# A change to a kernel

A Trainium2 kernel in Tile. Each change is traced through the code before it is run; then its result is given, and at the end why.

## The reference

~~~python
import numpy as np
import jax
import jax.numpy as jnp
def _softmax(x, axis=-1):
    return jax.nn.softmax(x, axis=axis)
def _gelu(x):
    return jax.nn.gelu(x, approximate=True)
def _silu(x):
    return jax.nn.silu(x)
def _sigmoid(x):
    return jax.nn.sigmoid(x)
def _layernorm(x, axis=-1, eps=1e-05):
    m = jnp.mean(x, axis=axis, keepdims=True)
    v = jnp.var(x, axis=axis, keepdims=True)
    return (x - m) / jnp.sqrt(v + eps)
def _scatter_add(tgt, idx, src, axis=0):
    return tgt.at[idx].add(src)
def _segment_sum(src, seg, n):
    return jax.ops.segment_sum(src, seg, n)
kernel_name = 'mk_gnn_preln_d1_gnn_r8_4bba0d'
def setup_inputs(seed: int=0):
    np.random.seed(seed)
    _w = jnp.asarray
    def _rec_inputs():
        import jax
        import jax.numpy as jnp
        _gk = jax.random.key(seed)
        x = -0.000202 + 1 * jax.random.normal(jax.random.fold_in(_gk, 1), (12500, 128), jnp.float32)
        src = jax.random.randint(jax.random.fold_in(_gk, 2), (400000,), 0, 12500, jnp.int32)
        dst = jnp.minimum((12500 * jax.random.uniform(jax.random.fold_in(_gk, 3), (400000,)) ** 2.0).astype(jnp.int32), 99999)
        _o = jnp.argsort(dst, stable=True)
        src = src[_o]
        dst = dst[_o]
        edge_attr_20 = jax.random.uniform(jax.random.fold_in(_gk, 12), (400000, 20), jnp.float32, 0.0, 1)
        edge_weight = jax.random.uniform(jax.random.fold_in(_gk, 13), (400000,), jnp.float32, 0.0, 0.999998)
        return (x, src, dst, edge_attr_20, edge_weight)
    x, src, dst, edge_attr_20, edge_weight = _rec_inputs()
    def _L0_gnn_setup():
        import jax, jax.numpy as jnp
        import numpy as np
        from jax.scipy.special import erf
        N_NODES = 6250
        N_EDGES = 100000
        N_BASIS = 128
        N_RBF = 20
        N_FILT = 128
        def smu(x, alpha=0.01, mu=2.5):
            return ((1 + alpha) * x + (1 - alpha) * x * erf(mu * (1 - alpha) * x)) / 2
        key = jax.random.key(seed)
        ks = jax.random.split(key, 16)
        x = jax.random.normal(ks[0], (N_NODES, N_BASIS), dtype=jnp.float32)
        f_ij = jax.random.uniform(ks[1], (N_EDGES, N_RBF), dtype=jnp.float32)
        rcut_ij = jax.random.uniform(ks[2], (N_EDGES,), dtype=jnp.float32)
        idx_i = jnp.sort(jax.random.randint(ks[3], (N_EDGES,), 0, N_NODES))
        idx_j = jax.random.randint(ks[4], (N_EDGES,), 0, N_NODES)
        s = lambda n: 1.0 / np.sqrt(n)
        W_in2f = jax.random.normal(ks[5], (N_FILT, N_BASIS), dtype=jnp.float32) * s(N_BASIS)
        W_f1 = jax.random.normal(ks[6], (N_FILT, N_RBF), dtype=jnp.float32) * s(N_RBF)
        b_f1 = jnp.zeros((N_FILT,), jnp.float32)
        W_f2 = jax.random.normal(ks[7], (N_FILT, N_FILT), dtype=jnp.float32) * s(N_FILT)
        b_f2 = jnp.zeros((N_FILT,), jnp.float32)
        W_o1 = jax.random.normal(ks[8], (N_BASIS, N_FILT), dtype=jnp.float32) * s(N_FILT)
        b_o1 = jnp.zeros((N_BASIS,), jnp.float32)
        W_o2 = jax.random.normal(ks[9], (N_BASIS, N_BASIS), dtype=jnp.float32) * s(N_BASIS)
        b_o2 = jnp.zeros((N_BASIS,), jnp.float32)
        return dict(x=x, f_ij=f_ij, rcut_ij=rcut_ij, idx_i=idx_i, idx_j=idx_j, W_in2f=W_in2f, W_f1=W_f1, b_f1=b_f1, W_f2=W_f2, b_f2=b_f2, W_o1=W_o1, b_o1=b_o1, W_o2=W_o2, b_o2=b_o2)
    _L0_gnn_all = _L0_gnn_setup()
    _L0_gnn_in = {k: v for k, v in _L0_gnn_all.items() if k in ('W_in2f', 'W_f1', 'b_f1', 'W_f2', 'b_f2', 'W_o1', 'b_o1', 'W_o2', 'b_o2')}
    del _L0_gnn_all
    return {'x': x, 'src': src, 'dst': dst, 'edge_attr_20': edge_attr_20, 'edge_weight': edge_weight, 'L0_gnn_W_in2f': _L0_gnn_in['W_in2f'], 'L0_gnn_W_f1': _L0_gnn_in['W_f1'], 'L0_gnn_b_f1': _L0_gnn_in['b_f1'], 'L0_gnn_W_f2': _L0_gnn_in['W_f2'], 'L0_gnn_b_f2': _L0_gnn_in['b_f2'], 'L0_gnn_W_o1': _L0_gnn_in['W_o1'], 'L0_gnn_b_o1': _L0_gnn_in['b_o1'], 'L0_gnn_W_o2': _L0_gnn_in['W_o2'], 'L0_gnn_b_o2': _L0_gnn_in['b_o2']}
def reference(x, src, dst, edge_attr_20, edge_weight, L0_gnn_W_in2f, L0_gnn_W_f1, L0_gnn_b_f1, L0_gnn_W_f2, L0_gnn_b_f2, L0_gnn_W_o1, L0_gnn_b_o1, L0_gnn_W_o2, L0_gnn_b_o2):
    import jax
    import jax.numpy as jnp
    def _L0_gnn_ref(x, f_ij, rcut_ij, idx_i, idx_j, W_in2f, W_f1, b_f1, W_f2, b_f2, W_o1, b_o1, W_o2, b_o2):
        import jax, jax.numpy as jnp
        import numpy as np
        from jax.scipy.special import erf
        N_NODES = 6250
        N_EDGES = 100000
        N_BASIS = 128
        N_RBF = 20
        N_FILT = 128
        def smu(x, alpha=0.01, mu=2.5):
            return ((1 + alpha) * x + (1 - alpha) * x * erf(mu * (1 - alpha) * x)) / 2
        h = x @ W_in2f.T
        Wij = smu(f_ij @ W_f1.T + b_f1) @ W_f2.T + b_f2
        Wij = Wij * rcut_ij[:, None]
        x_ij = h[idx_j] * Wij
        agg = jax.ops.segment_sum(x_ij, idx_i, num_segments=h.shape[0])
        out = smu(agg @ W_o1.T + b_o1) @ W_o2.T + b_o2
        return out
    h = jnp.maximum(_layernorm(x, axis=-1), 0.0)
    x = x + _L0_gnn_ref(h, edge_attr_20, edge_weight, src, dst, L0_gnn_W_in2f, L0_gnn_W_f1, L0_gnn_b_f1, L0_gnn_W_f2, L0_gnn_b_f2, L0_gnn_W_o1, L0_gnn_b_o1, L0_gnn_W_o2, L0_gnn_b_o2)
    return x
_drawn_inputs = setup_inputs
def setup_inputs(seed=0):
    import zlib
    import numpy as np
    out = dict(_drawn_inputs(seed))
    spreads = {'L0_gnn_b_f1': (0.0, 0.1),
     'L0_gnn_b_f2': (0.0, 0.1),
     'L0_gnn_b_o1': (0.0, 0.1),
     'L0_gnn_b_o2': (0.0, 0.1)}
    factors = {}
    for name, (base, spread) in spreads.items():
        noise = np.random.default_rng([zlib.crc32(name.encode()), seed]).standard_normal(out[name].shape)
        drawn = base * np.exp(spread * noise) if base else spread * noise
        out[name] = jnp.asarray(drawn.astype(out[name].dtype))
    for name, factor in factors.items():
        out[name] = (out[name] * factor).astype(out[name].dtype)
    return out
~~~

## The kernel

This version passes the check below. Parts that the changes do not touch are left out, as marked.

~~~python
import math
from contextlib import ExitStack
import concourse.bass as bass
import concourse.tile as tile
from concourse import mybir
from concourse._compat import with_exitstack
from concourse.masks import make_identity
F32 = mybir.dt.float32
BF = mybir.dt.bfloat16
I32 = mybir.dt.int32
F16 = mybir.dt.float16
U8 = mybir.dt.uint8
# ... lines 13 to 16 left out
PSUM = bass.MemoryType.PSUM
P = 128
EPS = 1e-5
ALPHA, MU = 0.01, 2.5
ZS = MU * (1.0 - ALPHA) * math.sqrt(2.0)
GC = (1.0 - ALPHA) / ZS
LIN = ALPHA / GC
SUP = 8
# ... lines 25 to 35 stand in the diff
SIGMA = 4.6
ROW = P + 1
BIG = 2047.0
ZP = 128
ROUND = 12582912.0
NOBIN_ROW = float(1 << 17)
# ... lines 42 to 61 left out
):
    nc = tc.nc
    N, D = x.shape
    R, E = f_t.shape
    NT = E // P
# ... lines 67 to 73 left out
    sups = chunks(NT, SUP)
    NS = len(sups)
    PER = SUP // GRP
    NG = (NT + GRP - 1) // GRP
# ... lines 78 to 85 left out
    EPOCHS = len(eps_of)
    CAP, ZMIN = [], []
    for a, n in eps_of:
        last_groups = UNPAIRED / (SUP // GRP)
        paired = n - last_groups if 0 < len(CAP) < len(eps_of) - 1 else 0
        if not CAP:
            paired = max(0, n - last_groups - FIRST_PAIRED / (SUP // GRP))
        late_one = len(CAP) >= len(eps_of) - SENT_LAST
        every = LATE_OF[1] / LATE_OF[0] if late_one else EVERY[len(CAP)]
        if late_one and paired:
            paired = n - LATE_FREE / (SUP // GRP)
        mean = (n + WIDER * paired / every) * SUP * P * P / N
        dev = SIGMA * math.sqrt((n + 2 * WIDER * paired / every) * SUP * P * P / N)
        CAP.append(math.ceil((mean + dev) / P) * P)
        ZMIN.append(max(0, math.floor((n * SUP * P * P / N - dev) / ZP) * ZP) if len(ZMIN) < BUFS else 0)
# ... lines 101 to 104 left out
    assert all(NB * c + P + max(CAP) + 2 * int(BIG) < NOBIN_ROW and c < BIG - 1 for c in CAP)
    const = ctx.enter_context(tc.tile_pool(name="const", bufs=1))
    dram = ctx.enter_context(tc.tile_pool(name="dram", bufs=1, space=bass.MemoryType.DRAM))
    HEAD = 4
    h_dram = dram.tile([N + P, 3 * D], BF, name="h_dram")
# ... lines 110 to 116 stand in the diff
    tab = dram.tile([N + P, D], F32, name="tab")
    NEWS = 20
    BATCH = 6
    STACK = 6 * R
    w_parts = dram.tile([2 * (STACK + 3), P], BF, name="w_parts")
    f_parts = dram.tile([STACK * (NS - NEWS), SUP * P], BF, name="f_parts")
# ... lines 123 to 132 left out
    def rows_in_thirds():
        nc.vector.tensor_scalar(prow, pcol, float(WIN), -float(WIN), op0=ALU.is_ge, op1=ALU.mult)
        nc.vector.tensor_add(prow, prow, pcol)
        nc.vector.tensor_scalar(late, pcol, float(2 * WIN), -float(WIN), op0=ALU.is_ge, op1=ALU.mult)
        nc.vector.tensor_add(prow, prow, late)
        nc.vector.tensor_scalar(nrow, prow, -1.0, None, op0=ALU.mult)
# ... lines 139 to 148 left out
    def early_constants():
# ... lines 150 to 152 left out
        nc.vector.tensor_scalar(lift, ident, BIG, None, op0=ALU.mult)
        nc.vector.scalar_tensor_tensor(tri, irow, pcol, lift, op0=ALU.is_gt, op1=ALU.add)
        nc.vector.tensor_scalar(pneg, pcol, -1.0, None, op0=ALU.mult)
        nc.vector.memset(bad, 0.0)
# ... lines 157 to 159 left out
    bad = const.tile([P, 5 + 2 * EPOCHS], F32, name="bad")
    lh = const.tile([P, 2, NC], F32, name="lh")
    EARLY = eps_of[-SENT_LAST][0]
    kept_tile = EARLY * SUP
    ix_kept = const.tile([P, NT - kept_tile], I32, name="ix_kept")
    kept_rows = dram.tile([P, NT - kept_tile, ROW], F32, name="kept_rows")
    assert NB <= 256
    hi_w, lo_w = [const.tile([P, -(-NT // 4) * 4], U8, name=name) for name in ("hi_b", "lo_b")]
    hi_b, lo_b = hi_w[:, 0:NT], lo_w[:, 0:NT]
# ... lines 169 to 177 left out
    mark = const.tile([P, GRP], F32, name="mark")
# ... lines 179 to 184 left out
    shift = const.tile([P, 1], F32, name="shift")
# ... lines 186 to 217 left out
    def rows_of_h(b, n, xn, xt, left, hs, psum):
# ... lines 219 to 222 left out
        def normed():
            for j in range(n):
                nc.scalar.activation(xn[:, j], x_sb[:, b + j, :], AF.Identity, scale=rstd[:, b + j:b + j + 1],
                                     bias=down[:, b + j:b + j + 1])
# ... lines 227 to 239 left out
        def first_copy():
            nc.scalar.activation(hs[:, :n, 0, :], kept[0][:, :n], AF.Copy)
        def first_rest():
            nc.vector.tensor_sub(left[:, :n], kept[0][:, :n], hs[:, :n, 0, :])
        def second_copy():
            nc.scalar.activation(hs[:, :n, 1, :], left[:, :n], AF.Copy)
# ... lines 246 to 251 left out
        def written():
            for to in (h_dram, h_head)[:1 + (b < HEAD)]:
                nc.sync.dma_start(to[b * P:(b + n) * P, :].rearrange("(b p) d -> p b d", p=P),
                                  hs[:, :n].rearrange("p n k d -> p n (k d)"))
        kept = [None]
# ... lines 257 to 274 left out
    def half(unit, po, ge):
        w = width(unit)
        nc.tensor.matmul(po[:, :w], w_o1, agg[:, unit[0] * P:unit[0] * P + w], start=True, stop=True)
        nc.scalar.activation(ge[:, :w], po[:, :w], AF.Gelu, scale=ZS / LIN, bias=bz)
    def bent(unit, po, ge, sm):
        w = width(unit)
        nc.vector.tensor_add(sm[:, :w], po[:, :w], ge[:, :w])
# ... lines 282 to 285 left out
    def stored(unit, py, xr, ys, queue):
        b, n, rows = unit
        nc.vector.tensor_add(ys[:rows, :n], py[:rows, :n], xr[:rows, :n, :])
        if rows == P:
            queue.dma_start(bin_rows(out, b, n), ys[:, :n])
        else:
            queue.dma_start(out[b * P:N, :], ys[:rows, 0])
# ... lines 293 to 299 stand in the diff
        marks = ps1.tile([P, GRP * P], F32, name="irow_ps")
        irow_ps = marks[:, 0:P]
        bins_ps = marks[:, (GRP - 1) * P:(GRP - 1) * P + NB // 2]
        mark_at = (0, P, 2 * P, P)
        NF = 3
        fbufs = [ld.tile([P, SUP * P], F32, name=f"f{i}", bufs=1) for i in range(NF)]
        def fill(i, engine):
            engine.memset(fbufs[i], 1.0)
        FEW = 10 * SUP
        def parts_tile():
            return edge.tile([P, GRP, 3, D], BF, name="hs")
# ... lines 311 to 313 left out
        def bank(name):
            banks.append(banks.pop(0))
            return ps1.tile([P, GRP, P], F32, name=banks[-1])
        def whole_bins(to, sf, si):
            nc.vector.tensor_copy(sf, si)
            rounded(to, sf, si.bitcast(F32))
        def rounded(to, sf, between):
            nc.vector.tensor_scalar(between, sf, 1.0 / P, -(P - 1) / (2.0 * P), op0=ALU.mult, op1=ALU.add)
            nc.vector.tensor_scalar(between, between, ROUND, None, op0=ALU.add)
            nc.vector.tensor_scalar(to, between, -ROUND, None, op0=ALU.add)
        def head_of(c, bank=bank):
            a, n = c * CH, min(CH, NT - c * CH)
            s0, m = a // GRP, (n + GRP - 1) // GRP
            rw = rowp.tile([P, ROWS, ROW], F32, name="rw").rearrange("p q r -> p (q r)")
# ... lines 328 to 332 left out
            kept = [None]
# ... lines 334 to 346 left out
            def spread():
                pb = kept[0] = bank("pb")
# ... lines 349 to 405 left out
        nc.scalar.activation(irow_ps, irow, AF.Copy)
# ... lines 407 to 409 left out
        nc.gpsimd.dma_start(h_dram[NB * P:N + P, :], zero[:N + P - NB * P, 0:3 * D // 2].bitcast(BF))
# ... lines 411 to 429 left out
        groups = [(t0 + a, g) for t0, nt in sups for a, g in chunks(nt, GRP)]
        flow, rest_of = [], list(range(EARLY, NS))
        start, gap = eps_of[1][0], (eps_of[5][0] - eps_of[1][0]) // (NS - EARLY)
        for s in range(EARLY):
            flow.append(s)
            if s >= start and (s - start) % gap == gap - 1 and rest_of:
                flow.append(rest_of.pop(0))
        flow += rest_of
        place_of = {s: i for i, s in enumerate(flow)}
        seq = [s * PER + i for s in flow for i in range(PER) if s * PER + i < NG]
        def at(p):
            return seq[p] if p < len(seq) else NG
# ... lines 442 to 446 left out
        paired, host, wanting, since_pair = {}, {}, [], 0
        ends_of = [(a + n) * PER - 1 for a, n in eps_of]
        for p, g in enumerate(seq):
            if g // PER >= EARLY:
                continue
# ... lines 452 to 458 stand in the diff
            elif wanting and p >= wanting[0][0] + 5:
                host[g] = wanting.pop(0)[1]
                assert k == epoch[host[g] // PER]
        assert not wanting
        LATE_END = eps_of[-1][0] * PER - 1
        late_pairs = [g for g in range(EARLY * PER + 2, LATE_END - 3) if (g - EARLY * PER) % LATE_OF[1] >= LATE_OF[1] - LATE_OF[0]]
        pair_no = {g: i for i, g in enumerate(list(paired) + late_pairs)}
# ... lines 466 to 471 left out
        assert len(late_pairs) * GRP <= NB
        late_keys = mv.rearrange("p b s -> p (b s)")[:, NB:NB + len(late_pairs) * GRP].rearrange("p (g j) -> p g j", j=GRP)
        so_end = const.tile([P, NB], F16, name="so_end")
        def load(s):
            if s >= NS:
                return
            t0, nt = sups[s]
            e0, n = t0 * P, nt * P
            if place_of[s] >= NEWS:
                i = place_of[s] - NEWS
                whole = fbufs[(NEWS + i // 2) % NF].bitcast(BF)
                if i % 2 == 0 and i < 2 * NF:
                    nc.vector.memset(whole[96:P, :], 1.0)
                fb = whole[:, i % 2 * SUP * P:(i % 2 + 1) * SUP * P]
# ... lines 486 to 496 left out
        def targets(s):
            t0, nt = sups[s]
            e0, n = t0 * P, nt * P
            rb = ld.tile([P, SUP * P], U8, name="rbc", bufs=3)
            nc.sync.dma_start(rb[:, :n], rel_dram[:, e0:e0 + n].to_broadcast([P, n]))
            loaded[s] += (rb,)
            if s < FEW // SUP:
# ... lines 504 to 506 left out
        def window(s):
            hw = ld.tile([P, PER, D], BF, name="hw")
# ... lines 509 to 515 left out
        def pick_part(g):
# ... lines 517 to 520 left out
                onehot[s] = edge.tile([P, SUP * P], BF, name="oh", bufs=3)
            o, n = i * GRP * P, groups[g][1] * P
            oh = onehot[s][:, o:o + n]
# ... lines 524 to 539 left out
        def double(s, engine):
# ... lines 541 to 543 left out
            to = doubled[s] = cnt.tile([P, SUP, 2], F16, name="ed")
# ... lines 545 to 562 left out
            return cnt.tile([P, GRP * P], F32, name="hic", bufs=2)
        def places_of_counts(g, n):
            kept = s_of(g) >= EARLY
# ... lines 566 to 617 left out
        def count(g):
# ... lines 619 to 641 left out
            if g + 1 == BY:
# ... lines 643 to 646 left out
                nc.vector.tensor_scalar(bad[:, 3:4], mm[:, 0:1], float(ZMIN[0]), None, op0=ALU.is_gt)
            if (g + 1 in first or g + 1 == NG) and g != LATE_END:
                limits_of(epoch[g // PER], after)
        def limits_of(k, after):
# ... lines 651 to 656 left out
                nc.vector.tensor_scalar(bad[:, i:i + 1], mm[:, 0:1], float(CAP[k]), None, op0=ALU.is_gt)
                nc.vector.tensor_scalar(bad[:, i + 1:i + 2], mm[:, 1:2], float(ZMIN[k]), None, op0=ALU.is_lt)
        def read(g):
            if g >= NG:
                return
            n = groups[g][1] + (g in host)
            pc, sl = counts.pop(g)
            nc.vector.tensor_reduce(sl[:, :n], pc[:, :n], op=ALU.max, axis=AX.X)
            slots[g] = sl
        def number(g):
# ... lines 667 to 669 left out
            t0, hic = begins[k]
            if s_of(g) < EARLY:
                ix = cnt.tile([P, GRP + 1], I32, name="ix", bufs=12)
            else:
                ix = ix_kept[:, t - kept_tile:t - kept_tile + n]
            sl = slots.pop(g)
            taken[g] = ix
            if g in pair_no:
                key = cnt.tile([P, GRP], F32, name="key") if g in paired else late_keys[:, late_pairs.index(g)]
                nc.vector.scalar_tensor_tensor(key, sl[:, :n], BIG + CAP[k] - 2, hic[:, t - t0:t - t0 + n],
                                               op0=ALU.min, op1=ALU.add)
                keys_of[g] = key
                if g not in paired:
                    nc.scalar.activation(ix[:, :2], key[:, :2], AF.Copy)
                return
            nc.vector.scalar_tensor_tensor(ix[:, :n], sl[:, :n], BIG + CAP[k] - 1, hic[:, t - t0:t - t0 + n],
                                           op0=ALU.min, op1=ALU.add)
# ... lines 687 to 693 stand in the diff
                nc.tensor.transpose(kt[:, j * P:(j + 1) * P], keys_of[g][:, j:j + 1].to_broadcast([P, P]), ident)
            matched[g] = kt
        def match(g):
            kt, key = matched[g], keys_of.pop(g)
            pp = edge.tile([P, 6 * P], F32, name="mt", bufs=2)
            for i in range(2):
                nc.vector.scalar_tensor_tensor(pp[:, i * 2 * P:(i + 1) * 2 * P].rearrange("p (j e) -> p j e", j=2),
                                               kt[:, :2 * P].rearrange("p (j e) -> p j e", j=2), key[:, 2 + i:3 + i],
                                               onesb.unsqueeze(1).to_broadcast([P, 2, P]),
                                               op0=ALU.is_equal, op1=ALU.mult, accum_out=met_of(g, i))
            matched[g] = (kt, pp)
        def rank_left(g):
            kt = matched[g][0]
# ... lines 707 to 709 left out
        def place_left(g):
            kt, pp = matched[g]
            at_ = cnt.tile([P, 2], F32, name="at")
            nc.vector.tensor_tensor(at_, spot, kt[:, 2 * P:2 * P + 2], op=ALU.subtract)
            nc.vector.tensor_tensor(pp[:, 4 * P:].rearrange("p (j e) -> p j e", j=2),
                                    irow_ps.unsqueeze(1).to_broadcast([P, 2, P]),
                                    at_.unsqueeze(2).to_broadcast([P, 2, P]), op=ALU.is_equal)
        left_at = {}
        def number_left(g):
# ... lines 719 to 731 stand in the diff
        def late_left(g):
            i = late_pairs.index(g) % LATE_LEFTS
            if len(late_lefts) <= i // 3:
                late_lefts.append(edge.tile([P, GRP * P], F32, name="ge"))
            o = i % 3 * (ROW + 1)
            return late_lefts[i // 3][:, o:o + ROW + 1]
        LATE_LEFTS = 6
        def take_pairs(g):
            po, ms, k = matched.pop(g), mixed[g], epoch[s_of(g)]
            lt = cnt.tile([P, ROW + 1], F32, name="lt", bufs=6) if g in paired else late_left(g)
# ... lines 742 to 748 stand in the diff
        def new(g):
            return place_of[s_of(g)] >= NEWS
        def by_edge(g):
            return new(g) and s_of(g) < EARLY
        def hide(g):
# ... lines 754 to 758 left out
            pu_names.append(pu_names.pop(0))
            nc.tensor.matmul(pu[:, :n], w1s if new(g) else w_f1, loaded[g // PER][0][:, o:o + n], start=True, stop=True)
            units_of[g] = pu
        def bend(g):
# ... lines 763 to 765 left out
            ge = edge.tile([P, GRP * P], F32, name="ge")
            nc.scalar.activation(ge[:, :n], units_of[g][:, :n], AF.Gelu, scale=ZS)
            hidden[g] = ge
        def smooth(g):
            if g >= NG:
                return
            if new(g):
                units_of.pop(g)
                return
            n = groups[g][1] * P
            sm = edge.tile([P, GRP * P], F32, name="sm", bufs=3)
            nc.vector.scalar_tensor_tensor(sm[:, :n], units_of.pop(g)[:, :n], LIN, hidden[g][:, :n],
                                           op0=ALU.mult, op1=ALU.add)
            hidden[g] = sm
        rows_of = {}
        def gather(g):
# ... lines 782 to 785 left out
            oh, hw = onehot[g // PER], loaded[g // PER][2]
            ph = ps1.tile([P, GRP * P], F32, name="ph")
            if by_edge(g):
                for j in range(groups[g][1]):
                    a = o + j * P
                    nc.tensor.matmul(ph[:, j * P:(j + 1) * P], oh[:3 * WIN, a:a + P], hw[:3 * WIN, g % PER, :],
# ... lines 792 to 794 left out
            if g // PER < FEW // SUP:
                for q in range(3):
                    nc.tensor.matmul(ph[:, :n], hw[:, q * D:(q + 1) * D], oh[:, o:o + n], start=(q == 0), stop=(q == 2))
            else:
                nc.tensor.matmul(ph[:, :n], hw[:3 * WIN, g % PER, :], oh[:3 * WIN, o:o + n], start=True, stop=True)
            rows_of[g] = ph
        def take(g):
# ... lines 802 to 804 left out
            hg = edge.tile([P, GRP * P], F32, name="hg")
            if by_edge(g):
                t = groups[g][0]
                for j in range(groups[g][1]):
                    nc.scalar.activation(hg[:, j * P:(j + 1) * P], rows_of[g][:, j * P:(j + 1) * P], AF.Copy,
                                         scale=w_sb[:, t + j:t + j + 1])
                rows_of[g] = hg
                return
            nc.scalar.activation(hg[:, :n], rows_of[g][:, :n], AF.Copy)
            rows_of[g] = hg
        pws = {}
        def weigh(g):
# ... lines 817 to 819 left out
            pw = ps1.tile([P, GRP * P], F32, name="pw")
            pws[g] = pw
            if not new(g):
                nc.tensor.matmul(pw[:, :n], w_f2, hidden.pop(g)[:, :n], start=True, stop=True)
                return
            ge, fb, o = hidden.pop(g), loaded[g // PER][0], g % PER * GRP * P
            if not by_edge(g):
                nc.tensor.matmul(pw[:, :n], w_f2, ge[:, :n], start=True, stop=False)
                nc.tensor.matmul(pw[:, :n], wls, fb[:, o:o + n], start=False, stop=True)
                return
            for a in range(0, n, P):
                nc.tensor.matmul(pw[:, a:a + P], ge[:, a:a + P], w_f2, start=(a == 0), stop=False, skip_group_check=True)
            for a in range(0, n, P):
# ... lines 833 to 863 stand in the diff
                mixed[g] = ms
                return
            mt = edge.tile([P, 6 * P], F32, name="mt", bufs=2)[:, :GRP * P]
            if new(g):
                nc.vector.tensor_tensor(mt[:, :n], pws.pop(g)[:, :n], rows_of.pop(g)[:, :n], op=ALU.mult)
                mixed[g] = mt
                return
            nc.vector.scalar_tensor_tensor(mt[:, :n], pws.pop(g)[:, :n], b2, rows_of.pop(g)[:, :n],
                                           op0=ALU.add, op1=ALU.mult)
            mixed[g] = mt
        def turn(g):
# ... lines 875 to 878 left out
            mt = mixed.pop(g)
            for j in range(n):
                if s_of(g) < EARLY:
                    nc.tensor.transpose(pt[:, j, :], mt[:, j * P:(j + 1) * P], ident)
                else:
                    nc.tensor.matmul(pt[:, j, :], mt[:, j * P:(j + 1) * P], w_o1, start=True, stop=True)
            mixed[g] = pt
        def send(g):
            if by_edge(g):
# ... lines 888 to 894 stand in the diff
                nc.scalar.activation(ms[:, j, 0:P], pt[:, j], AF.Copy, scale=w_sb[:, t + j:t + j + 1])
            if s_of(g) >= EARLY:
                nc.scalar.dma_start(kept_rows[:, t - kept_tile:t - kept_tile + n, :], ms[:, :n, :])
                return
            scatter(g, ms)
        def places_in(g, ms):
            t, n = groups[g]
            m = epoch[s_of(g)] // BUFS
            if m:
                nc.scalar.activation(ms[:, :n, P], lo_b[:, t:t + n], AF.Identity, bias=mark[:, m:m + 1])
            else:
                nc.scalar.activation(ms[:, :n, P], lo_b[:, t:t + n], AF.Copy)
        def scatter(g, ms):
# ... lines 908 to 919 stand in the diff
                k = epoch[g // PER]
                i = nc.gpsimd.indirect_dma_start(
                    out=(wide if g in host or g in pair_no else bufs)[k][:, :],
                    out_offset=bass.IndirectOffsetOnAxis(ap=ix, axis=0), in_=rows, in_offset=None)
                apart(i, f"slots{k}", f"slots{k}")
                if g < BY:
                    apart(i, "cleared", "filled")
# ... lines 927 to 934 left out
        def behind(k, c, n):
            i = order_of[k].index(c) + n
            return order_of[k][i] if i < len(order_of[k]) else None
        def fetch(k, c):
# ... lines 939 to 942 left out
            rw = rowp.tile([P, ROWS, ROW], F32, name="rw")
# ... lines 944 to 986 left out
        def fold():
            dst = plain.pop(0)
            w = dst.shape[1]
            po = ps1.tile([P, GRP * P], F32, name=("pu", "ph")[len(folded) % 2])
# ... lines 991 to 1022 left out
        LEFT = 24
        def few_places():
            nc.vector.scalar_tensor_tensor(lo_b[:, 0:FEW], hi_b[:, 0:FEW], -float(P), ssf, op0=ALU.mult, op1=ALU.add)
        def other_starts():
            m = tiles_of(0)
            nc.vector.tensor_scalar(begins[0][1][:, FEW:m], hi_b[:, FEW:m], float(CAP[0]), -BIG, op0=ALU.mult, op1=ALU.add)
# ... lines 1029 to 1038 left out
        def single_bank(name):
            return ps1.tile([P, GRP, P], F32, name=name)
        onehot[0] = edge.tile([P, SUP * P], BF, name="oh", bufs=3)
        loaded[0] = (fbufs[0], None, h_first.rearrange("p b k d -> p (b k d)"))
        pu, pw, ph, pt = [ps1.tile([P, GRP * P], F32, name=name) for name in ("pu", "pw", "ph", "pt")]
# ... lines 1044 to 1050 stand in the diff
            0, 1, *[rw[:, j * GRP:(j + 1) * GRP, 0:P] for j in range(3)], h_first,
            lambda name: {"pt": pt, "ph": ph}[name].rearrange("p (j e) -> p j e", j=GRP))
        spin = bank("pb")
        def idle(n):
            for _ in range(n):
# ... lines 1056 to 1060 left out
        def smooth_cut(o, w):
            nc.vector.scalar_tensor_tensor(sm[:, o:o + w], pu[:, o:o + w], LIN, ge[:, o:o + w], op0=ALU.mult, op1=ALU.add)
# ... lines 1063 to 1065 left out
        def take_cut(o, w):
            nc.scalar.activation(hg[:, o:o + w], ph[:, o:o + w], AF.Copy)
        def weigh_cut(o, w):
            nc.tensor.matmul(pw[:, o:o + w], w_f2, sm[:, o:o + w], start=True, stop=True)
        def mix_cut(o, w):
            nc.vector.scalar_tensor_tensor(mt[:, o:o + w], pw[:, o:o + w], b2, hg[:, o:o + w], op0=ALU.add, op1=ALU.mult)
        def turn_tile(j):
            nc.tensor.transpose(pt[:, j * P:(j + 1) * P], mt[:, j * P:(j + 1) * P], ident)
        def send_tile(j, ix):
            nc.scalar.activation(ms[:, j, 0:P], pt[:, j * P:(j + 1) * P], AF.Copy, scale=w_sb[:, j:j + 1])
            scatter_tile(0, ms, ix, j)
# ... lines 1077 to 1079 left out
        stats(edge, 0)
        nc.scalar.activation(rstd[:, 0:1], mv[:, 0:1, 1], AF.Sqrt, bias=eps)
# ... lines 1082 to 1085 left out
        for b in range(1, HEAD):
            stats(edge, b)
        nc.tensor.transpose(pw[:FEW, 0:P], dsf, ident)
        spread_tiles(0, pb0, 0, 1)
        turned()
        nc.scalar.activation(few, pw[:FEW, 0:P], AF.Copy)
# ... lines 1092 to 1096 left out
        nc.scalar.activation(rstd[:, 1:HEAD], mv[:, 1:HEAD, 1], AF.Sqrt, bias=eps)
# ... lines 1098 to 1109 left out
        nc.scalar.activation(w_f2, w_f2, AF.Copy, scale=GC)
# ... lines 1111 to 1345 left out
        HALF = SUP * P // 2
        def splitting(s0, c, h, early_one):
# ... lines 1348 to 1372 left out
            def kept_away():
                to = f_parts[(s0 - NEWS) * STACK:(s0 - NEWS + c) * STACK, h * HALF:(h + 1) * HALF]
                to = to.rearrange("(r x) e -> r x e", x=6)
# ... lines 1376 to 1482 left out
        assert not todo and by_edge(seq[-1])
        pu_names[:] = ["pu"]
        wanted = units
        def homes():
# ... lines 1487 to 1497 left out
            for name in ("hg", "sm", "hg", "sm", "sm"):
                yield edge.tile([P, GRP * P], F32, name=name, bufs=3 if name == "sm" else 2)
            yield zero[:, 0:GRP * P]
            yield edge.tile([P, 6 * P], F32, name="mt", bufs=2)[:, :GRP * P]
# ... lines 1502 to 1508 left out
        def biased(n):
            if 0 <= n < len(wanted):
                with_bias(*rows_got[n], nc.vector)
        back = {}
# ... lines 1513 to 1532 stand in the diff
            for a, b, at_ in ((0, n, met), (n, len(pair_no), more_met)):
                by_pair = at_[:, :2 * (b - a)].rearrange("p (g i) -> p g i", i=2)
                for i in range(2):
                    nc.tensor.matmul(few_met[:, a:b], ones_h, by_pair[:, :, i], start=(i == 0), stop=(i == 1))
# ... lines 1537 to 1543 stand in the diff
            nc.vector.tensor_scalar(bad[:, 0:1], ends[:, 0:1], 0.0, None, op0=ALU.is_lt)
            nc.vector.tensor_scalar(bad[:, 1:2], ends[:, 1:2], float(WIN - 1), None, op0=ALU.is_gt)
            bs = const.tile([P, 1], F32, name="bs")
            nc.vector.tensor_reduce(bs, bad, op=ALU.add, axis=AX.X)
            pn = ps1.tile([P, GRP * P], F32, name="pc")[:, 0:1]
# ... lines 1549 to 1552 left out
        since, of_left, ranks = [so_end], {}, {}
        def count_left(g):
            i = late_pairs.index(g)
            so = rings[1][:, i % 8]
            rows_of_bins(epoch[s_of(g)])
            nc.vector.scalar_tensor_tensor(so, bin_row, left_of[g][1], since[0], op0=ALU.is_equal, op1=ALU.add)
# ... lines 1559 to 1563 left out
        def place_of_left(g):
            k = epoch[s_of(g)]
            pc, sl = of_left.pop(g)
            nc.vector.tensor_reduce(sl[:, 0:1], pc[:, 0], op=ALU.max, axis=AX.X)
            ix = ranks[g] = cnt.tile([P, GRP + 1], I32, name="ix", bufs=12)
            nc.vector.scalar_tensor_tensor(ix[:, 0:1], sl[:, 0:1], BIG + CAP[k] - 1, left_of[g][1],
                                           op0=ALU.min, op1=ALU.add)
        g1 = EARLY * PER
# ... lines 1572 to 1576 left out
        for g in range(g1, NG):
            k = chores(g)
            refill(g + AHEAD_OF)
            if g + 2 in late_pairs:
                spread_keys(g + 2)
                match(g + 2)
            if g + 1 in late_pairs:
                permute(g + 1)
# ... lines 1585 to 1591 stand in the diff
                place_left(g + 2)
            if g - 1 in late_pairs:
                place_of_left(g - 1)
            if g in late_pairs:
                number_left(g)
# ... lines 1597 to 1613 left out
                latest[name] = rowp.tile(shape, F32, name=name, **({"bufs": 2} if name == "se" else {}))
            return latest[name][:, i % 3 * GRP:i % 3 * GRP + units[i][1]]
        def fetch_unit(i):
            if i < len(units):
                b, n, _ = units[i]
                rw = thirds["rw"][i] = third("rw", i, [P, ROWS, ROW])
# ... lines 1620 to 1628 left out
        def summed_up(i):
            n, rw, se = units[i][1], thirds["rw"].pop(i), thirds["se"].pop(i)
# ... lines 1631 to 1635 left out
        def bend_unit(i):
            w = width(units[i])
            ge = edge.tile([P, GRP * P], F32, name="ge")
            nc.scalar.activation(ge[:, :w], part_of(units[i]), AF.Gelu, scale=ZS / LIN, bias=bz)
            sm = bent_of[i] = edge.tile([P, SUP * P], BF, name="oh", bufs=3).bitcast(F32)
            engine = nc.gpsimd if units[i][1] == GRP else nc.vector
            engine.tensor_add(sm[:, :w], part_of(units[i]), ge[:, :w])
        def rest_unit(i):
            if 0 <= i < len(units):
                out_of[i] = ps1.tile([P, GRP, P], F32, name=("pu", "ph", "pw", "pt")[i % 4])
                rest(units[i], bent_of.pop(i), out_of[i])
        def store_unit(i):
            if not 0 <= i < len(units):
# ... lines 1649 to 1655 stand in the diff
                nc.gpsimd.tensor_add(ys, ys, xr)
                nc.sync.dma_start(bin_rows(out, b, n), ys)
            else:
                stored(unit, py, xr, ys, nc.sync)
        for i in range(4 * 3):
# ... lines 1661 to 1679 left out
    with tc.If(flag > 0):
        with tc.tile_pool(name="gl", bufs=1) as gl, tc.tile_pool(name="gps", bufs=1, space=PSUM) as gps:
# ... lines 1682 to 1688 left out
            nc.vector.tensor_scalar(drop, pcol, float(N), None, op0=ALU.add)
            before = gl.tile([P, P], F32, name="before")
            nc.vector.tensor_scalar(before, irow, pcol, None, op0=ALU.is_lt)
            fb = gl.tile([R + 1, P], F32, name="gfb")
            nc.vector.memset(fb, 1.0)
            with tc.For_i(0, NT, 1) as t:
# ... lines 1695 to 1701 left out
                h3 = gl.tile([P, 3 * D], BF, name="gh3")
# ... lines 1703 to 1705 left out
                hg = gl.tile([P, D], F32, name="ghg")
# ... lines 1707 to 1726 left out
                pw = gps.tile([P, P], F32, name="gpw")
                nc.tensor.matmul(pw, onesb[0:1], b2row, start=True, stop=False)
                nc.tensor.matmul(pw, sm, w_f2, start=False, stop=True)
                ms = gl.tile([P, P], F32, name="gms")
# ... lines 1731 to 1738 left out
                ix = gl.tile([P, 1], I32, name="gix")
# ... lines 1740 to 1752 left out
        with tc.tile_pool(name="gfin", bufs=1) as fin, tc.tile_pool(name="gfps", bufs=1, space=PSUM) as fps:
            for unit in units:
                xr, ys = fin.tile([P, GRP, P], F32, name="xr"), fin.tile([P, GRP, P], F32, name="ys")
                ge, sm = fin.tile([P, GRP * P], F32, name="fge"), fin.tile([P, GRP * P], F32, name="fsm")
                po, py = fps.tile([P, GRP * P], F32, name="gpo"), fps.tile([P, GRP, P], F32, name="gpy")
# ... lines 1758 to 1800 left out
~~~

## The check

Each version is built for the chip and then run in the instruction-level simulator with its race detector on. The run must end, and the outputs must be finite and agree with the reference within bounds. A version can fail by a data race, a semaphore race, a deadlock, NaN or inf, wrong values, a read of memory that it has not written, or a refusal by the build. The simulator fills memory that was never written with NaN and refuses most reads of bytes that still belong to an earlier tile. Tile gives a tile its slot at its first write; tiles of one tag take their slots in the order in which the code first writes them, while other ready work may be reordered; a deadlock over slots is found when the kernel is built.

## Change 1, to the kernel above

~~~diff
--- before.py
+++ after.py
@@ -25,11 +25,12 @@
 GRP = 4
 WIN = 42
 PARTS = (59, 58, 58, 58, 47, 37, 27, 24, 16, 7)
-EVERY = (3,) + (2.5,) * 7
+EVERY = (3,) * 5 + (2.5,) * 3
 UNPAIRED = 10
 FIRST_PAIRED = 50
-LATE_OF = 2, 3
+LATE_OF = 1, 3
 LATE_FREE = 6
+LEFT = 120
 WIDER = 0.17
 SENT_LAST = 2
 BUFS = 3
@@ -110,7 +111,7 @@
     h_head = dram.tile([HEAD * P, 3 * D], BF, name="h_head")
     rel_dram = dram.tile([1, E], U8, name="rel_dram")
     SPILL = P + int(BIG) + max(CAP)
-    SPILLS = 4
+    SPILLS = 3
     stores = [dram.tile([NB * CAP[k] + SPILLS * SPILL, ROW], F32, name=f"buf{k}") for k in range(min(BUFS, EPOCHS))]
     bufs = [stores[k % BUFS][0:NB * CAP[k], :] for k in range(EPOCHS)]
     wide = [stores[k % BUFS][0:NB * CAP[k] + SPILLS * SPILL, :] for k in range(EPOCHS)]
@@ -293,7 +294,7 @@
     with tc.tile_pool(name="ld", bufs=4) as ld, \
             tc.tile_pool(name="edge", bufs=2) as edge, \
             tc.tile_pool(name="cnt", bufs=3) as cnt, \
-            tc.tile_pool(name="msg", bufs=8) as msg, \
+            tc.tile_pool(name="msg", bufs=9) as msg, \
             tc.tile_pool(name="row", bufs=4) as rowp, \
             tc.tile_pool(name="ps1", bufs=1, space=PSUM) as ps1, \
             tc.manual_schedule(engines={ET.PE, ET.DVE, ET.Activation, ET.SP}):
@@ -452,7 +453,7 @@
             since_pair += 1
             k = epoch[g // PER]
             if (since_pair >= (math.floor, math.ceil)[len(paired) % 2](EVERY[k]) and (k or p >= FIRST_PAIRED)
-                    and seq[p - 1] // PER < EARLY and g + UNPAIRED < ends_of[k]):
+                    and max(seq[p - 2:p]) // PER < EARLY and g + UNPAIRED < ends_of[k]):
                 paired[g] = len(paired)
                 wanting.append((p, g))
                 since_pair = 0
@@ -687,7 +688,7 @@
             if g in host:
                 nc.vector.scalar_tensor_tensor(ix[:, GRP:], sl[:, GRP:], BIG + CAP[k] - 1, left_of[host[g]][1],
                                                op0=ALU.min, op1=ALU.add)
-        keys_of, left_of, matched, apart_of = {}, {}, {}, {}
+        keys_of, left_of, matched = {}, {}, {}
         def spread_keys(g):
             kt = ps1.tile([P, GRP * P], F32, name="pt" if g in paired else "pw")
             for j in range(2):
@@ -719,13 +720,13 @@
             (po, at_), i = left_at.pop(g), SPILLS * epoch[s_of(g)] + pair_no[g] % SPILLS
             nc.vector.tensor_scalar(at_, po, NOBIN_ROW, drow[:, i:i + 1], op0=ALU.add, op1=ALU.min)
         def permute(g):
-            pp, cd = matched.pop(g)[1], apart_of.pop(g)
+            pp, ms = matched.pop(g)[1], mixed[g]
             po = ps1.tile([P, GRP * P], F32, name="pt")
             for j in range(3):
                 w = ROW + 1 if j == 2 else ROW
                 for i in range(2):
                     o = (4 + i if j == 2 else 2 * i + j) * P
-                    nc.tensor.matmul(po[:, j * (ROW + 1):j * (ROW + 1) + w], pp[:, o:o + P], cd[:, i, :w],
+                    nc.tensor.matmul(po[:, j * (ROW + 1):j * (ROW + 1) + w], pp[:, o:o + P], ms[:, i, ROW:ROW + w],
                                      start=(i == 0), stop=(i == 1))
             matched[g] = po
         late_lefts = []
@@ -742,7 +743,7 @@
             at_ = cnt.tile([P, 1], F32, name="lat")
             o = 2 * (ROW + 1)
             left_at[g] = (lt[:, ROW:], at_)
-            nc.scalar.activation(ms[:, 1::2, :], po[:, :o].rearrange("p (j r) -> p j r", j=2)[:, :, 0:ROW], AF.Copy)
+            nc.scalar.activation(ms[:, :, ROW:2 * ROW], po[:, :o].rearrange("p (j r) -> p j r", j=2)[:, :, 0:ROW], AF.Copy)
             nc.scalar.activation(lt, po[:, o:o + ROW + 1], AF.Copy)
             left_of[g] = (lt[:, :ROW], at_)
         units_of = {}
@@ -833,31 +834,37 @@
                 nc.tensor.matmul(pw[:, a:a + P], fb[:, o + a:o + a + P], wls, start=False, stop=(a + P == n),
                                  skip_group_check=True)
         mixed = {}
+        def message_tile():
+            return msg.tile([P, 2 * (2 * ROW + 1)], F32, name="ms")
+        def as_rows(ms):
+            return ms[:, :GRP * ROW].rearrange("p (j r) -> p j r", r=ROW)
+        def as_pairs(ms):
+            return ms.rearrange("p (u r) -> p u r", u=2)
+        def by_tile(pairs):
+            return pairs[:, :, 0:2 * ROW].rearrange("p u (a r) -> p a u r", a=2)
         def mix(g):
             if g >= NG:
                 return
             n = groups[g][1] * P
             if by_edge(g):
                 t, n = groups[g]
-                ms = msg.tile([P, GRP, ROW], F32, name="ms")
+                ms = message_tile()
                 pw, hg = pws.pop(g), rows_of.pop(g)
                 if g in paired:
                     k = epoch[s_of(g)]
                     m, t0, hic = k // BUFS, *begins[k]
-                    cd = msg.tile([P, 2, ROW + 1], F32, name="cd", bufs=2)
-                    pw, hg = [v.rearrange("p (j f) -> p j f", f=P) for v in (pw, hg)]
+                    ms = mixed[g] = as_pairs(ms)
+                    pw, hg = [v.rearrange("p (a u f) -> p a u f", a=2, f=P) for v in (pw, hg)]
                     nc.scalar.activation(taken[g][:, :2], keys_of[g][:, :2], AF.Copy)
-                    nc.vector.tensor_tensor(cd[:, :, 0:P], pw[:, 2:], hg[:, 2:], op=ALU.mult)
-                    nc.vector.tensor_tensor(ms[:, 0::2, 0:P], pw[:, :2], hg[:, :2], op=ALU.mult)
-                    for to, a in ((cd, t + 2), (ms[:, 0::2], t)):
-                        if m:
-                            nc.scalar.activation(to[:, :, P], lo_b[:, a:a + 2], AF.Identity, bias=mark[:, m:m + 1])
-                        else:
-                            nc.scalar.activation(to[:, :, P], lo_b[:, a:a + 2], AF.Copy)
-                    nc.scalar.activation(cd[:, :, P + 1], hic[:, t + 2 - t0:t + 4 - t0], AF.Identity, bias=shift)
-                    apart_of[g] = cd
-                    mixed[g] = ms
+                    nc.vector.tensor_tensor(by_tile(ms)[:, :, :, 0:P], pw, hg, op=ALU.mult)
+                    place = lo_b[:, t:t + GRP].rearrange("p (a u) -> p a u", a=2)
+                    if m:
+                        nc.scalar.activation(by_tile(ms)[:, :, :, P], place, AF.Identity, bias=mark[:, m:m + 1])
+                    else:
+                        nc.scalar.activation(by_tile(ms)[:, :, :, P], place, AF.Copy)
+                    nc.scalar.activation(ms[:, :, 2 * ROW], hic[:, t + 2 - t0:t + 4 - t0], AF.Identity, bias=shift)
                     return
+                ms = as_rows(ms)
                 nc.vector.tensor_tensor(ms[:, :n, 0:P], pw.rearrange("p (j f) -> p j f", f=P)[:, :n],
                                         hg.rearrange("p (j f) -> p j f", f=P)[:, :n], op=ALU.mult)
                 places_in(g, ms)
@@ -888,7 +895,7 @@
                 scatter(g, mixed.pop(g))
                 return
             t, n = groups[g]
-            ms = msg.tile([P, GRP, ROW], F32, name="ms")
+            ms = as_rows(message_tile())
             places_in(g, ms)
             pt = mixed.pop(g)
             for j in range(n):
@@ -908,12 +915,12 @@
             ix = taken.pop(g)
             if g in pair_no:
                 for j in range(2):
-                    scatter_rows(g, ms[:, 2 * j:2 * j + 2].rearrange("p j r -> p (j r)"), ix[:, j:j + 1])
+                    scatter_rows(g, ms[:, j, 0:2 * ROW], ix[:, j:j + 1])
                 return
             for j in range(groups[g][1]):
                 scatter_tile(g, ms, ix, j)
             if g in host:
-                scatter_rows(g, left_of.pop(host[g])[0], ix[:, GRP:])
+                scatter_rows(g, left_of.pop(host[g])[0][:LEFT], ix[:LEFT, GRP:])
         def scatter_tile(g, ms, ix, j):
                 scatter_rows(g, ms[:, j, :], ix[:, j:j + 1])
         def scatter_rows(g, rows, ix):
@@ -1044,7 +1051,7 @@
         ge, hg = [edge.tile([P, GRP * P], F32, name=name) for name in ("ge", "hg")]
         sm = edge.tile([P, GRP * P], F32, name="sm", bufs=3)
         mt = edge.tile([P, 6 * P], F32, name="mt", bufs=2)[:, :GRP * P]
-        ms = msg.tile([P, GRP, ROW], F32, name="ms")
+        ms = as_rows(message_tile())
         few = edge.tile([FEW, P], U8, name="few", bufs=1)
         rw = rowp.tile([P, ROWS, ROW], F32, name="rw")
         normed, turned, shorn, product, first_part, other_parts, first_copy, first_rest, *_ = rows_of_h(
@@ -1513,20 +1520,16 @@
         def refill(g):
             if g < NG:
                 t, n = groups[g]
-                back[g] = msg.tile([P, GRP, ROW], F32, name="ms")
+                ms, kept = message_tile(), kept_rows[:, t - kept_tile:t - kept_tile + n, :]
                 if g in pair_no:
                     t0, hic = begins[epoch[s_of(g)]]
-                    if late_pairs.index(g) % 5 < 3:
-                        cd = edge.tile([P, SUP * P], BF, name="oh", bufs=3).bitcast(F32)[:, :2 * (ROW + 1)]
-                        cd = apart_of[g] = cd.rearrange("p (j r) -> p j r", j=2)
-                    else:
-                        cd = apart_of[g] = msg.tile([P, 2, ROW + 1], F32, name="cd", bufs=2)
-                    nc.sync.dma_start(back[g][:, 0::2, :], kept_rows[:, t - kept_tile:t - kept_tile + 2, :])
-                    nc.sync.dma_start(cd[:, :, 0:ROW], kept_rows[:, t - kept_tile + 2:t - kept_tile + 4, :])
-                    nc.scalar.activation(cd[:, :, P + 1], hic[:, t + 2 - t0:t + 4 - t0], AF.Identity, bias=shift)
-                    mixed[g] = back[g]
+                    ms = back[g] = mixed[g] = as_pairs(ms)
+                    for a in range(2):
+                        nc.sync.dma_start(ms[:, :, a * ROW:(a + 1) * ROW], kept[:, 2 * a:2 * a + 2, :])
+                    nc.scalar.activation(ms[:, :, 2 * ROW], hic[:, t + 2 - t0:t + 4 - t0], AF.Identity, bias=shift)
                     return
-                nc.sync.dma_start(back[g][:, :n, :], kept_rows[:, t - kept_tile:t - kept_tile + n, :])
+                back[g] = as_rows(ms)
+                nc.sync.dma_start(back[g][:, :n, :], kept)
         def flag_formed():
             few_met = ps1.tile([P, GRP * P], F32, name="pc")[:, :len(pair_no)]
             n = min(len(pair_no), 3 * D // 2)
@@ -1537,7 +1540,7 @@
             least_met = const.tile([P, 1], F32, name="least_met")
             nc.vector.tensor_reduce(least_met, few_met, op=ALU.min, axis=AX.X)
             i = 4 + 2 * EPOCHS
-            nc.vector.tensor_scalar(bad[:, i:i + 1], least_met, float(P), None, op0=ALU.is_lt)
+            nc.vector.tensor_scalar(bad[:, i:i + 1], least_met, float(2 * P - LEFT), None, op0=ALU.is_lt)
             ends = const.tile([P, 2], F32, name="ends")
             nc.vector.tensor_reduce(ends[:, 0:1], lh[:, 0], op=ALU.min, axis=AX.X)
             nc.vector.tensor_reduce(ends[:, 1:2], lh[:, 1], op=ALU.max, axis=AX.X)
@@ -1585,7 +1588,7 @@
                 take_pairs(g + 1)
             scatter(g, back.pop(g))
             if g - 3 in late_pairs:
-                scatter_rows(g - 3, left_of.pop(g - 3)[0], ranks.pop(g - 3)[:, 0:1])
+                scatter_rows(g - 3, left_of.pop(g - 3)[0][:LEFT], ranks.pop(g - 3)[:LEFT, 0:1])
             parts(lo + (hi - lo) // 2)
             if g + 2 in late_pairs:
                 rank_left(g + 2)
@@ -1649,7 +1652,7 @@
                 return
             py, (was, xr), unit = out_of.pop(i), rows_got.pop(0), units[i]
             assert was == unit
-            ys = msg.tile([P, GRP, ROW], F32, name="ms")[:, :, 0:P]
+            ys = as_rows(message_tile())[:, :, 0:P]
             if i % 3 == 1 and i < len(units) - 8:
                 b, n, rows = unit
                 nc.scalar.activation(ys, py, AF.Copy)
~~~

### Trace

1. The hunks, in order.
- `EVERY`, `LATE_OF = 1, 3`: enter `CAP`, `paired`, `late_pairs`; global `LEFT = 120` is new.
- `SPILLS` 4 to 3: size of `stores` and `wide`, index `i` into `drow`.
- Pool `msg` goes from 8 to 9 bufs.
- The pairing rule looks two places back in `seq`.
- `apart_of` is removed.
- `permute` reads `ms[:, i, ROW:ROW + w]` in place of `cd`.
- `take_pairs` writes `ms[:, :, ROW:2 * ROW]`.
- `mix`: tag "ms" grows to 518 floats, new views, tag "cd" is gone.
- `send`, the head code and `store_unit` take `as_rows(message_tile())`.
- `scatter`: pair rows `ms[:, j, 0:2 * ROW]`; left rows cut to `[:LEFT]`.
- `refill`: two DMAs into the pair view, no "oh" or "cd" tile.
- `flag_formed`: threshold `2 * P - LEFT`.
- Late loop: left rows and `ranks` cut to `[:LEFT]`.

2. Layout of a paired tile. ROW = 129, so each half u of `as_pairs` has 259 floats. `by_tile` maps (a, u, r) to offset u·259 + a·129 + r. The view `"p (a u f) -> p a u f"` of `pw` makes edge tile j = 2a + u. Tiles 0 and 1 land at `ms[:, u, 0:128]`, tiles 2 and 3 at `ms[:, u, 129:257]`. `place` uses the same split, so columns 128 and 257 hold the place of tiles u and 2 + u. Column 258 takes `hic[:, t + 2 - t0:t + 4 - t0]`. All 259 columns are written. `permute` reads 129:258 (w = 129) or 129:259 (w = 130), which is the old `cd[:, i, :w]` column for column.

3. Overwrite in place. `take_pairs` copies `po` into the columns that `permute` has read. The copy reads `po`, which those matmuls write, so it follows them; each j = 2 matmul also reads `ms`, and Tile tracks that write-after-read on the tile. `scatter` then sends 258 contiguous floats: own row, partner row, as before. In `refill`, `kept[:, 0:2]` fills columns 0:129 and `kept[:, 2:4]` fills 129:258; column 258 comes from the activation, and `mixed[g]` is set before `permute(g + 1)` needs it, given the refill distance `AHEAD_OF`, whose line is left out.

4. Operands. The merged `tensor_tensor` reads `pw` from PSUM and `hg` from SBUF: one PSUM input, which is the limit the Trainium skill, "PSUM — Partial Sum Buffer", sets for VectorE. Its output pattern has three free dims, all steps inside the row (259, 129, 1). A paired group needs 4 tiles: NT = 3125, NS = 391, NG = 782, and only group 781 is short; pairs have `g // PER < EARLY` or g < `LATE_END - 3`. Space: "ms" goes from 8 × 2064 to 9 × 2072 bytes (9 × 2080 padded, 18720 against 16640), and "cd", 2 × 1056, goes: growth −32 bytes.

5. Which `LEFT` do the new lines read? The kernel body holds the unchanged line `LEFT = 24`, printed just above `def few_places():`, inside the `with` block of the kernel function. An assignment there makes `LEFT` a local of that function. `scatter` and `flag_formed` are closures of the same function, and the late loop is its own body, so all three resolve the name to the local, never to the global 120. Is the local bound at first use? `scatter(g, ...)` is defined before that line but called from the flow after it (the head code, which starts at `def single_bank`, comes later still), so there is no unbound name and the build goes on with 24. Lines that might rebind `LEFT` later are left out; the printed value is 24.

6. Effect on the fast path. `left_of.pop(host[g])[0][:LEFT]` with `ix[:LEFT, GRP:]` scatters 24 rows of leftovers. `place_left` gives each unmatched edge of tiles 2 and 3 a rank, and there are 256 − met of them. Rows of rank 24 and above are dropped. The counts for them are still taken, so the dropped slots keep cleared or older contents: a store is reused every `BUFS` = 3 epochs, and `mark[:, m]` tags the place column. Slots below `ZMIN` are a concern: `ZMIN` suggests the lowest slots are left uncleared because they are sure to be filled. A counted slot whose row is dropped would then stay unwritten and hold NaN when `fetch` reads it. The clearing lines are left out, but the check `mm[:, 1:2] ... is_lt ZMIN[k]` raising `bad` points to that reading.

7. Effect on the flag. The threshold becomes 2·128 − 24 = 232. The passing code demands met ≥ 128 of 256, and the change aims at 136. An edge of tiles 2 and 3 meets only when its key equals one of 256 keys of tiles 0 and 1, with NB = 98 bins: 2.6 keys per bin, a bin is empty with probability about e^−2.6 = 0.07, and the key also holds the slot rank, so matching is bounded by the smaller count per bin. The mean of min of two Poisson(2.6) counts is about 1.7, giving met near 167, far under 232. So `bad[:, i]` is 1, and `tc.If(flag > 0)` runs the general path, with its own gather, `tab` and final loop over `units` into `out`.

8. Does the fallback save the result? It rewrites `out` after the fast path, so missing rows alone give no wrong output, provided the fallback is correct on these inputs; most of it is left out and the passing version need not have run it. It runs 3125 loop trips, a long run with a time-out risk. The fast path, however, runs unconditionally before it. With `ZMIN` > 0 for epochs 0 to 2 (epoch 0: 59 × 8 × 16384 / 12500 = 619 mean, dev about 120, ZMIN = 384), leftovers take slots throughout the epoch in count order, so many fall below 384 in epochs 1 and 2 and in epoch 0 after place 50. About 89 − 24 = 65 rows per pair are dropped. Those slots are read by `fetch` and summed by matmul, where NaN times zero is NaN, so NaN arises on the way in `agg`, before the fallback starts.

9. Remaining places. `CAP`: epochs 1 to 4 use `every` 3, matching the pairing rule's `EVERY[k]`; late `every` = 3/1. `late_pairs` takes offsets with remainder 2, one in three, so fewer `late_keys` columns and `late_left` slots are used. `SPILLS = 3`: `i = 3k + pair_no % 3`; the lines that build `drow` are left out and are untouched, so they either follow `SPILLS` or hold a wider table. The stricter pairing rule only removes candidates. With a ninth "ms" slot, no slot cycle shows.

10. Weighing. The layout change closes in steps 2 to 4. The fault is the shadowed name: `LEFT` is 24 on every schedule. Its first consequence is unwritten slots below `ZMIN` read in the fast path, which the simulator fills with NaN; that ranks above a time-out in the fallback or a rescue by it. The forecast is NaN on the way.

Verdict before the run: it produces NaN or inf (chance of passing: 22 in 100).

### Result

The version produced NaN or inf.

~~~text
NonfiniteError: buf0_63 has 1161 nan elements, 0.5859375%
~~~

## Trying a fix

Steps 5 and 6 found this: the local `LEFT = 24` hides `LEFT = 120`. In `buf0_63`, 1161 NaN elements are 9 rows of `ROW` = 129, and 0.5859375% makes 1536 rows read. A distinct name for 120 leaves unprinted users of 24 alone.

~~~diff
--- before.py
+++ after.py
@@ -31,5 +31,5 @@
 LATE_OF = 1, 3
 LATE_FREE = 6
-LEFT = 120
+LEFT_ROWS = 120
 WIDER = 0.17
 SENT_LAST = 2
@@ -921,5 +921,5 @@
                 scatter_tile(g, ms, ix, j)
             if g in host:
-                scatter_rows(g, left_of.pop(host[g])[0][:LEFT], ix[:LEFT, GRP:])
+                scatter_rows(g, left_of.pop(host[g])[0][:LEFT_ROWS], ix[:LEFT_ROWS, GRP:])
         def scatter_tile(g, ms, ix, j):
                 scatter_rows(g, ms[:, j, :], ix[:, j:j + 1])
@@ -1541,5 +1541,5 @@
             nc.vector.tensor_reduce(least_met, few_met, op=ALU.min, axis=AX.X)
             i = 4 + 2 * EPOCHS
-            nc.vector.tensor_scalar(bad[:, i:i + 1], least_met, float(2 * P - LEFT), None, op0=ALU.is_lt)
+            nc.vector.tensor_scalar(bad[:, i:i + 1], least_met, float(2 * P - LEFT_ROWS), None, op0=ALU.is_lt)
             ends = const.tile([P, 2], F32, name="ends")
             nc.vector.tensor_reduce(ends[:, 0:1], lh[:, 0], op=ALU.min, axis=AX.X)
@@ -1589,5 +1589,5 @@
             scatter(g, back.pop(g))
             if g - 3 in late_pairs:
-                scatter_rows(g - 3, left_of.pop(g - 3)[0][:LEFT], ranks.pop(g - 3)[:LEFT, 0:1])
+                scatter_rows(g - 3, left_of.pop(g - 3)[0][:LEFT_ROWS], ranks.pop(g - 3)[:LEFT_ROWS, 0:1])
             parts(lo + (hi - lo) // 2)
             if g + 2 in late_pairs:
~~~

All five uses and the threshold now read 120, so every leftover of a pair with at least 136 met edges is sent; the estimated 89 fits. Tile shapes and space stay as built. What remains is what the stopped run hid: `SPILLS` = 3 reusing spill rows sooner, the in-place copy in `take_pairs`, and the new pairing schedule's capacities. None shows a fault in printed code, so a pass is likely. Chance of passing: 85 in 100.

The patched version passed the check.

The run bears out that the fault lay in reading the local `LEFT = 24`; it does not show which of the three changed lines needed the new name, and it was in the simulator, not on a chip. This cures the fault and gives up nothing of the change. The forecast's "All five uses and the threshold" miscounts: four slice bounds and the threshold make five. That unprinted code uses 24 was a guess.

## Why change 1 failed

The rule comes from the code, through Python scoping: a name assigned inside the kernel function is local to it and to its closures, whatever the module holds. Before the change `LEFT = 24` did no harm here, because the left rows went out whole, all 128 of them, and `flag_formed` compared with `float(P)`.

On a chip the fast path would sum stale DRAM rows, but the threshold of 232 likely raises the flag, and the fallback rewrites `out`. That is not run, so harm is unsettled.

The trace in hindsight. Step 5 decided it by resolving `LEFT` to the local 24; steps 6 and 8 carried that to unwritten slots below `ZMIN[0]` = 384, which recounts.

Step 8 is false in one place: "NaN arises on the way in `agg`". The message reports the NaN in `buf0_63`, the DRAM store itself. Step 9 is false where it says fewer `late_left` slots are used: with 16 supers in the first late epoch, offsets 2, 5, ..., 26 give nine late pairs, and `late_pairs.index(g) % LATE_LEFTS` still reaches all six slots.

Step 5 rested on no left-out line rebinding `LEFT`, step 6 on left-out clearing lines, step 7 on an estimate of met (167, not run), steps 3 and 9 on the left-out `AHEAD_OF` and `drow`. The result supports uncleared slots, and shows that the NaN comes before any fallback or time-out. In the patched version the threshold is 136 in place of 232; it keeps the layout and `SPILLS = 3` and passes in the simulator.

To carry over. When a change adds a module-level constant and uses it inside the kernel function or its closures, search the function body for an assignment to the same name. If the value cuts a scatter, check whether the dropped rows' slots are cleared before they are read.
